# Earlier start and deeper overlap for a fused GCN-plus-LayerNorm kernel: split first loads, a double-buffered symmetric sum, transposes queued further ahead, and warm-up instructions

A Trainium2 kernel in raw Bass, reviewed for correctness before it was run.

## The reference

~~~python
import numpy as np
import jax
import jax.numpy as jnp
def _softmax(x, axis=-1):
    return jax.nn.softmax(x, axis=axis)
def _gelu(x):
    return jax.nn.gelu(x, approximate=True)
def _silu(x):
    return jax.nn.silu(x)
def _sigmoid(x):
    return jax.nn.sigmoid(x)
def _layernorm(x, axis=-1, eps=1e-05):
    m = jnp.mean(x, axis=axis, keepdims=True)
    v = jnp.var(x, axis=axis, keepdims=True)
    return (x - m) / jnp.sqrt(v + eps)
def _scatter_add(tgt, idx, src, axis=0):
    return tgt.at[idx].add(src)
def _segment_sum(src, seg, n):
    return jax.ops.segment_sum(src, seg, n)
kernel_name = 'mk_adj_resnorm_d1_adj_r2_5c7c2e'
def setup_inputs(seed: int=0):
    np.random.seed(seed)
    _w = jnp.asarray
    def _rec_inputs():
        import jax
        import jax.numpy as jnp
        _gk = jax.random.key(seed)
        x = 7.22e-05 + 1 * jax.random.normal(jax.random.fold_in(_gk, 1), (1354, 512), jnp.float32)
        _a = jax.random.bernoulli(jax.random.fold_in(_gk, 2), 0.0014771, (1354, 1354))
        _a = jnp.logical_or(_a, jnp.swapaxes(_a, -1, -2))
        _a = jnp.logical_or(_a, jnp.eye(1354, dtype=bool))
        _af = _a.astype(jnp.float32)
        _d = jnp.maximum(_af.sum(-1), 1.0) ** (-0.5)
        _af = _af * _d[..., :, None] * _d[..., None, :]
        adj = _af
        return (x, adj)
    x, adj = _rec_inputs()
    def _L0_gnn_setup():
        import jax, jax.numpy as jnp
        import numpy as np
        N = 4096
        D = 512
        def adjacent_mat(adj):
            adj = adj + jnp.eye(adj.shape[0], dtype=adj.dtype)
            deg = jnp.sum(adj, axis=1)
            dinv = jnp.where(deg > 0, deg ** (-0.5), 0.0).astype(adj.dtype)
            return dinv[:, None] * adj * dinv[None, :]
        key = jax.random.key(seed)
        k1, k2 = jax.random.split(key)
        x = jax.random.normal(k1, (N, D), dtype=jnp.float32)
        Coefficient2 = 1e-08 * jnp.ones((N, N), dtype=jnp.float32)
        A = jax.random.uniform(k2, (N, N), dtype=jnp.float32)
        return {'x': x, 'Coefficient2': Coefficient2, 'A': A}
    _L0_gnn_all = _L0_gnn_setup()
    _L0_gnn_in = {k: v for k, v in _L0_gnn_all.items() if k in ()}
    del _L0_gnn_all
    return {'x': x, 'adj': adj}
def reference(x, adj):
    import jax
    import jax.numpy as jnp
    def _L0_gnn_ref(x, Coefficient2, A):
        import jax, jax.numpy as jnp
        import numpy as np
        N = 4096
        D = 512
        def adjacent_mat(adj):
            adj = adj + jnp.eye(adj.shape[0], dtype=adj.dtype)
            deg = jnp.sum(adj, axis=1)
            dinv = jnp.where(deg > 0, deg ** (-0.5), 0.0).astype(adj.dtype)
            return dinv[:, None] * adj * dinv[None, :]
        A_c = jax.lax.stop_gradient(A)
        adj = adjacent_mat((A_c + A_c.T) * 0.5)
        y = Coefficient2 @ adj
        y = y @ x
        return y
    x = _layernorm(x + _L0_gnn_ref(x, adj, adj), axis=-1)
    return x
_drawn_inputs = setup_inputs
def setup_inputs(seed=0):
    import zlib
    import numpy as np
    out = dict(_drawn_inputs(seed))
    spreads = {}
    factors = {}
    for name, (base, spread) in spreads.items():
        noise = np.random.default_rng([zlib.crc32(name.encode()), seed]).standard_normal(out[name].shape)
        drawn = base * np.exp(spread * noise) if base else spread * noise
        out[name] = jnp.asarray(drawn.astype(out[name].dtype))
    for name, factor in factors.items():
        out[name] = (out[name] * factor).astype(out[name].dtype)
    return out
~~~

## The kernel before

This version passed the check below.

~~~python
import concourse.bass as bass
from concourse import mybir
from contextlib import ExitStack
def gcn_residual_layernorm_kernel(nc: bass.Bass, x: bass.AP, adj: bass.AP, out: bass.AP):
    fp32 = mybir.dt.float32
    f32r = mybir.dt.float32r
    ALU = mybir.AluOpType
    ACT = mybir.ActivationFunctionType
    P = 128
    N, D = x.shape
    NT = (N + P - 1) // P
    TAIL = N - (NT - 1) * P
    FULL = NT - 1
    G1 = 6
    G2 = NT - G1
    SW = G1 * P
    NBANK = 8
    TRB = (6, 7)
    NSPLIT = 4
    NX = 4
    EPS = 1e-5
    TINY = 1.17549435e-38
    TR = 4
    def rows(t):
        return TAIL if t == NT - 1 else P
    def bank2(m):
        return (6, 7, 0, 1, 2)[m - G1]
    def bank3(i):
        return (3 + i) % NBANK
    chunks = []
    chunks_after = []
    rowchunks_after = []
    for k in range(NT):
        for i in range(k, NT, TR):
            chunks.append(("row", k, i, min(i + TR, NT)))
        rowchunks_after.append(len(chunks))
        for i in range(k + 1, NT, TR):
            chunks.append(("col", k, i, min(i + TR, NT)))
        chunks_after.append(len(chunks))
    def step_chunks(k):
        return range(chunks_after[k - 1] if k else 0, chunks_after[k])
    N1, N2 = NT, 2 * NT
    NN = N2 + 2 * NT
    def split_half(n):
        i, h = divmod(n - N2, 2)
        return i, (0, G1) if h == 0 else (G1, NT)
    ctx = ExitStack()
    with ctx:
        def sb(name, shape, dt=fp32):
            return ctx.enter_context(nc.sbuf_tensor(name, shape, dt))
        def sem(name):
            return ctx.enter_context(nc.semaphore(name))
        A = sb("A", [P, NT, N])
        AT = sb("AT", [P, NT, N])
        w_hi = sb("w_hi", [P, NSPLIT, SW], f32r)
        w_lo = sb("w_lo", [P, NSPLIT, SW], f32r)
        v_hi = sb("v_hi", [P, NT, D], f32r)
        v_lo = sb("v_lo", [P, NT, D], f32r)
        xs = sb("xs", [P, NX, D])
        ident = sb("ident", [P, P])
        ident2 = sb("ident2", [P, P])
        deg2 = sb("deg2", [P, NT])
        degc = sb("degc", [P, NT])
        power = sb("power", [P, NT])
        dinv = sb("dinv", [P, NT])
        dinvh = sb("dinvh", [P, NT])
        mhalf = sb("mhalf", [P, 1])
        stats = sb("stats", [P, NT, 6])
        mv = sb("mv", [P, NT, 2])
        veps = sb("veps", [P, NT])
        rstd = sb("rstd", [P, NT])
        bank = [ctx.enter_context(nc.psum_tensor(f"bank{b}", [P, 512], fp32)) for b in range(NBANK)]
        strip_here = [sem(f"strip_here{k}") for k in range(NT)]
        tail_here = sem("tail_here")
        x_here = [sem(f"x_here{s}") for s in range(NX)]
        consts = sem("consts")
        fills = sem("fills")
        tr_done = sem("tr_done")
        tr_out = sem("tr_out")
        diag_done = sem("diag_done")
        s_done = sem("s_done")
        degc_done = sem("degc_done")
        pow_done = sem("pow_done")
        dinv_done = sem("dinv_done")
        hi_done = sem("hi_done")
        lo_done = sem("lo_done")
        z_hi = sem("z_hi")
        z_lo = sem("z_lo")
        mm_done = sem("mm_done")
        acc_done = sem("acc_done")
        dinvh_done = sem("dinvh_done")
        u_raw = sem("u_raw")
        u_hi = sem("u_hi")
        u_lo = sem("u_lo")
        res_done = sem("res_done")
        st_done = sem("st_done")
        ag_done = sem("ag_done")
        ve_done = sem("ve_done")
        rs_done = sem("rs_done")
        ln_done = sem("ln_done")
        out_done = [sem(f"out_done{s}") for s in range(NX)]
        block = ctx.enter_context(nc.Block())
        def wait_acc(eng, m):
            if m == G1 - 1:
                eng.wait_ge(mm_done, N1)
            elif m == NT - 1:
                eng.wait_ge(mm_done, N2)
            else:
                eng.wait_ge(acc_done, m + 1 if m < G1 else m)
        @block.sync
        def _(sp):
            def load_x(n):
                t = n % NT
                if n >= NX:
                    if n - NX < NT:
                        sp.wait_ge(z_hi, n - NX + 1)
                        sp.wait_ge(z_lo, n - NX + 1)
                    else:
                        j = n - NX - NT
                        sp.wait_ge(out_done[(n - NX) % NX], 16 * ((j // NX) + 1))
                sp.dma_start(xs[:rows(t), n % NX, :], x[t * P:t * P + rows(t), :]).then_inc(x_here[n % NX], 16)
            for k in range(NT):
                r, c = k * P, (k + 1) * P
                if k < FULL:
                    sp.dma_start(A[:, k, r:N], adj[r:c, r:N]).then_inc(strip_here[k], 16)
                if k + 1 < FULL:
                    sp.dma_start(A[:, k + 1:FULL, r:c],
                                 adj[c:FULL * P, r:c].rearrange("(t p) c -> p t c", p=P)).then_inc(strip_here[k], 16)
                if k == 0:
                    sp.dma_start(A[0:64, FULL, :], adj[FULL * P:FULL * P + 64, :]).then_inc(tail_here, 16)
                    sp.dma_start(A[64:TAIL, FULL, :], adj[FULL * P + 64:N, :]).then_inc(tail_here, 16)
                load_x(k)
            for n in range(NT, NT + NX):
                load_x(n)
            for i in range(NT):
                s = (NT + i) % NX
                sp.wait_ge(ln_done, i + 1)
                sp.dma_start(out[i * P:i * P + rows(i), :], xs[:rows(i), s, :]).then_inc(out_done[s], 16)
                if i + NX < NT:
                    load_x(NT + i + NX)
            for s in range(NX):
                sp.wait_ge(out_done[s], 16 * sum((NT + i) % NX == s for i in range(NT)))
        @block.gpsimd
        def _(pool):
            nc.gpsimd.memset(ident[:], 0.0).then_inc(fills, 1)
            nc.gpsimd.memset(ident2[:], 0.0).then_inc(fills, 1)
            pool.wait_ge(fills, 2)
            nc.gpsimd.affine_select(out=ident[:], in_=ident[:], compare_op=ALU.not_equal, fill=1.0, base=0,
                                    pattern=[[-1, P]], channel_multiplier=1).then_inc(consts, 1)
            nc.gpsimd.affine_select(out=ident2[:], in_=ident2[:], compare_op=ALU.not_equal, fill=2.0, base=0,
                                    pattern=[[-1, P]], channel_multiplier=1).then_inc(consts, 1)
            nc.gpsimd.memset(mhalf[:], -0.5).then_inc(consts, 1)
            pool.wait_ge(consts, 3)
            nc.gpsimd.memset(AT[64:P, FULL, :], 0.0).then_inc(consts, 1)
            pool.wait_ge(consts, 4)
            for k in range(NT):
                p, r = rows(k), k * P
                pool.wait_ge(tr_done, (chunks_after[k - 1] if k else 0) + 1)
                nc.gpsimd.tensor_tensor(A[:p, k, r:r + p], A[:p, k, r:r + p], ident2[:p, :p],
                                        ALU.add).then_inc(diag_done, 1)
                pool.wait_ge(degc_done, k + 1)
                nc.gpsimd.tensor_tensor(power[:p, k:k + 1], degc[:p, k:k + 1], mhalf[:p, :],
                                        ALU.pow).then_inc(pow_done, 1)
            for i in range(NT):
                p = rows(i)
                pool.wait_ge(ve_done, i + 1)
                nc.gpsimd.tensor_tensor(rstd[:p, i:i + 1], veps[:p, i:i + 1], mhalf[:p, :],
                                        ALU.pow).then_inc(rs_done, 1)
        def split_source(n):
            if n < N1:
                return A[:rows(n), n, 0:SW], rows(n), SW
            if n < N2:
                k = n - N1
                return A[:rows(k), k, SW:N], rows(k), N - SW
            i, (k0, k1) = split_half(n)
            return AT[:, k0:k1, i * P:i * P + rows(i)], P, (k1 - k0) * rows(i)
        def slot(w, n):
            src, p, width = split_source(n)
            dst = w[:p, n % NSPLIT, 0:width]
            if n >= N2:
                dst = dst.rearrange("p (k c) -> p k c", c=rows(split_half(n)[0]))
            return dst
        @block.scalar
        def _(act):
            def hi(n):
                if n < N1:
                    act.wait_ge(s_done, n + 1)
                if n >= NSPLIT:
                    act.wait_ge(mm_done, n - NSPLIT + 1)
                nc.scalar.activation(slot(w_hi, n), split_source(n)[0], ACT.Copy).then_inc(hi_done, 1)
            def u_high(m):
                act.wait_ge(mm_done, N1 + m + 1)
                if m < G1:
                    act.wait_ge(u_raw, m + 1)
                    nc.scalar.activation(v_hi[:, m, :], A[:, m, 0:D], ACT.Copy).then_inc(u_hi, 1)
                else:
                    p = rows(m)
                    wait_acc(act, m)
                    nc.scalar.activation(v_hi[:p, m, :], bank[bank2(m)][:p, :], ACT.Copy,
                                         scale=dinvh[:p, m:m + 1]).then_inc(u_hi, 1)
            act.wait_ge(consts, 4)
            for k in range(NT):
                for c in step_chunks(k):
                    kind, _, i0, i1 = chunks[c]
                    act.wait_ge(tr_done, c + 1)
                    src = bank[TRB[c % 2]]
                    if kind == "row":
                        w = min(i1 * P, N) - i0 * P
                        nc.scalar.activation(AT[:rows(k), k, i0 * P:i0 * P + w], src[:rows(k), 0:w],
                                             ACT.Copy).then_inc(tr_out, 1)
                        continue
                    r = rows(k)
                    full = min(i1, FULL)
                    if full > i0:
                        ins = nc.scalar.activation(AT[:, i0:full, k * P:(k + 1) * P],
                                                   src[:, 0:(full - i0) * P].rearrange("p (t c) -> p t c", c=P),
                                                   ACT.Copy)
                    if i1 == NT:
                        ins = nc.scalar.activation(AT[:TAIL, FULL, k * P:(k + 1) * P],
                                                   src[:TAIL, (FULL - i0) * P:(NT - i0) * P], ACT.Copy)
                    ins.then_inc(tr_out, 1)
                hi(k)
                p = rows(k)
                act.wait_ge(dinv_done, k + 1)
                act.wait_ge(x_here[k % NX], 16 * (k // NX + 1))
                nc.scalar.activation(v_hi[:p, k, :], xs[:p, k % NX, :], ACT.Copy,
                                     scale=dinv[:p, k:k + 1]).then_inc(z_hi, 1)
            for n in range(N1, N1 + 3):
                hi(n)
            act.wait_ge(dinvh_done, NT)
            for m in range(G1):
                wait_acc(act, m)
                nc.scalar.activation(A[:, m, 0:D], bank[m][:, :], ACT.Copy,
                                     scale=dinvh[:, m:m + 1]).then_inc(u_raw, 1)
            hi(N1 + 3)
            for n in range(N1 + 4, N2 + 3):
                hi(n)
                if n - N1 - 4 < G1:
                    u_high(n - N1 - 4)
            for m in range(G1, NT):
                u_high(m)
            for n in range(N2 + 3, NN):
                hi(n)
        @block.vector
        def _(dve):
            def lo(n):
                dve.wait_ge(hi_done, n + 1)
                if n >= NSPLIT:
                    dve.wait_ge(mm_done, n - NSPLIT + 1)
                nc.vector.tensor_tensor(slot(w_lo, n), split_source(n)[0], slot(w_hi, n).bitcast(fp32),
                                        ALU.subtract).then_inc(lo_done, 1)
            def u_low(m):
                p = rows(m)
                dve.wait_ge(u_hi, m + 1)
                if m < G1:
                    nc.vector.tensor_tensor(v_lo[:, m, :], A[:, m, 0:D], v_hi[:, m, :].bitcast(fp32),
                                            ALU.subtract).then_inc(u_lo, 1)
                else:
                    nc.vector.scalar_tensor_tensor(v_lo[:p, m, :], bank[bank2(m)][:p, :], dinvh[:p, m:m + 1],
                                                   v_hi[:p, m, :].bitcast(fp32), ALU.mult,
                                                   ALU.subtract).then_inc(u_lo, 1)
            def finish(i):
                p, s = rows(i), (NT + i) % NX
                dve.wait_ge(mm_done, N2 + 2 * i + 2)
                dve.wait_ge(x_here[s], 16 * ((NT + i) // NX + 1))
                nc.vector.tensor_tensor(xs[:p, s, :], bank[bank3(i)][:p, :], xs[:p, s, :],
                                        ALU.add).then_inc(res_done, 1)
                dve.wait_ge(res_done, i + 1)
                nc.vector.bn_stats(stats[:p, i, :], xs[:p, s, :]).then_inc(st_done, 1)
                dve.wait_ge(st_done, i + 1)
                nc.vector.bn_aggr(mv[:p, i, :], stats[:p, i, :]).then_inc(ag_done, 1)
                dve.wait_ge(ag_done, i + 1)
                nc.vector.tensor_scalar(veps[:p, i:i + 1], mv[:p, i, 1:2], EPS, None, ALU.add).then_inc(ve_done, 1)
                dve.wait_ge(rs_done, i + 1)
                nc.vector.tensor_scalar(xs[:p, s, :], xs[:p, s, :], mv[:p, i, 0:1], rstd[:p, i:i + 1],
                                        ALU.subtract, ALU.mult).then_inc(ln_done, 1)
            for k in range(NT):
                p = rows(k)
                dve.wait_ge(tr_out, rowchunks_after[k])
                dve.wait_ge(diag_done, k + 1)
                dve.wait_ge(tr_done, chunks_after[k])
                nc.vector.scalar_tensor_tensor(A[:p, k, :], A[:p, k, :], 1.0, AT[:p, k, :], ALU.mult, ALU.add,
                                               accum_out=deg2[:p, k:k + 1]).then_inc(s_done, 1)
                dve.wait_ge(s_done, k + 1)
                nc.vector.tensor_scalar(degc[:p, k:k + 1], deg2[:p, k:k + 1], 0.5, TINY, ALU.mult,
                                        ALU.max).then_inc(degc_done, 1)
                lo(k)
                dve.wait_ge(pow_done, k + 1)
                nc.vector.scalar_tensor_tensor(dinv[:p, k:k + 1], deg2[:p, k:k + 1], 0.0, power[:p, k:k + 1],
                                               ALU.is_gt, ALU.mult).then_inc(dinv_done, 1)
                dve.wait_ge(z_hi, k + 1)
                nc.vector.scalar_tensor_tensor(v_lo[:p, k, :], xs[:p, k % NX, :], dinv[:p, k:k + 1],
                                               v_hi[:p, k, :].bitcast(fp32), ALU.mult, ALU.subtract).then_inc(z_lo, 1)
                nc.vector.tensor_scalar(dinvh[:p, k:k + 1], dinv[:p, k:k + 1], 0.5, None,
                                        ALU.mult).then_inc(dinvh_done, 1)
            dve.wait_ge(dinvh_done, NT)
            for n in range(N1, N1 + 4):
                lo(n)
            for n in range(N1 + 4, N2 + 3):
                lo(n)
                if n - N1 - 4 < G1:
                    u_low(n - N1 - 4)
            for m in range(G1, NT):
                u_low(m)
            done = 0
            for n in range(N2 + 3, NN):
                lo(n)
                if (n - N2) % 2 == 0:
                    finish(done)
                    done += 1
            while done < NT:
                finish(done)
                done += 1
        @block.tensor
        def _(pe):
            def transposes(c):
                kind, k, i0, i1 = chunks[c]
                if c >= 2:
                    pe.wait_ge(tr_out, c - 1)
                dst = bank[TRB[c % 2]]
                for i in range(i0, i1):
                    at = (i - i0) * P
                    if kind == "row":
                        src, p, w = A[:rows(i), i, k * P:k * P + rows(k)], rows(k), rows(i)
                    else:
                        src, p, w = A[:rows(k), k, i * P:i * P + rows(i)], rows(i), rows(k)
                    last = nc.tensor.transpose(dst[:p, at:at + w], src, ident[:w, :w])
                last.then_inc(tr_done, 1)
            def product(n, dst, col, k, first, last):
                p, m = rows(k), dst.shape[0]
                hi = w_hi[:p, n % NSPLIT, col:col + m]
                lo = w_lo[:p, n % NSPLIT, col:col + m]
                nc.tensor.matmul(dst, lo, v_hi[:p, k, :], start=first, stop=False)
                nc.tensor.matmul(dst, hi, v_lo[:p, k, :], start=False, stop=False)
                return nc.tensor.matmul(dst, hi, v_hi[:p, k, :], start=False, stop=last)
            def step_transposes(k):
                if k < FULL:
                    pe.wait_ge(strip_here[k], 32 if k + 1 < FULL else 16)
                return list(step_chunks(k))
            pe.wait_ge(consts, 1)
            for k in range(2):
                todo = step_transposes(k)
                if k == 0:
                    pe.wait_ge(tail_here, 32)
                for c in todo:
                    transposes(c)
            for k in range(NT):
                todo = step_transposes(k + 2) if k + 2 < NT else []
                pe.wait_ge(hi_done, k + 1)
                pe.wait_ge(lo_done, k + 1)
                pe.wait_ge(z_hi, k + 1)
                pe.wait_ge(z_lo, k + 1)
                for m in range(G1):
                    if todo:
                        transposes(todo.pop(0))
                    ins = product(k, bank[m][:, :], m * P, k, k == 0, k == NT - 1)
                    if k == NT - 1 and m < G1 - 1:
                        ins.then_inc(acc_done, 1)
                ins.then_inc(mm_done, 1)
            for k in range(NT):
                n = N1 + k
                pe.wait_ge(hi_done, n + 1)
                pe.wait_ge(lo_done, n + 1)
                for m in range(G1, NT):
                    if k == 0:
                        if bank2(m) in TRB:
                            pe.wait_ge(tr_out, len(chunks))
                        else:
                            pe.wait_ge(u_raw, bank2(m) + 1)
                    ins = product(n, bank[bank2(m)][:rows(m), :], (m - G1) * P, k, k == 0, k == NT - 1)
                    if k == NT - 1 and m < NT - 1:
                        ins.then_inc(acc_done, 1)
                ins.then_inc(mm_done, 1)
            for n in range(N2, NN):
                i, (k0, k1) = split_half(n)
                pe.wait_ge(hi_done, n + 1)
                pe.wait_ge(lo_done, n + 1)
                if k0 == 0:
                    if bank3(i) in (3, 4, 5) and i < NBANK:
                        pe.wait_ge(u_raw, bank3(i) + 1)
                    elif i < NBANK:
                        pe.wait_ge(u_lo, NT)
                    else:
                        pe.wait_ge(res_done, i - NBANK + 1)
                for k in range(k0, k1):
                    if i == 0:
                        pe.wait_ge(u_lo, k + 1)
                    ins = product(n, bank[bank3(i)][:rows(i), :], (k - k0) * rows(i), k, k == 0, k == NT - 1)
                ins.then_inc(mm_done, 1)
_INS = ["x", "adj"]
def kernel(**inputs):
    import numpy as _np
    import concourse.bacc as _bacc
    from concourse import mybir as _mybir
    from concourse.bass_utils import run_bass_kernel_spmd as _run
    nc = _bacc.Bacc("TRN2", target_bir_lowering=False, num_devices=1)
    arrays, args = {}, []
    for name in _INS:
        a = _np.ascontiguousarray(inputs[name])
        arrays[f"in_{name}"] = a
        args.append(nc.dram_tensor(f"in_{name}", a.shape, _mybir.dt.from_np(a.dtype), kind="ExternalInput").ap())
    shape = inputs["x"].shape
    args.append(nc.dram_tensor("out", shape, _mybir.dt.from_np(_np.dtype("float32")), kind="ExternalOutput").ap())
    gcn_residual_layernorm_kernel(nc, *args)
    r = _run(nc, [arrays], core_ids=[0])
    return r.results[0]["out"]
~~~

## The change

The change shortens the start of the kernel and keeps TensorE fed. The first column strip and first row arrive in smaller DMAs, on four semaphores that are waited for separately, and warm-up matmuls and one early activation run while the data is in flight. The symmetric sum now goes into a two-slot buffer `S` in two column halves, so the hi/lo split of the first 768 columns can begin before the second half is summed. GpSimd copies the second half back into `A` for the second product pass. Transposes for later steps are drawn from one `pending` queue, one per product slot, instead of exactly two steps ahead.

~~~diff
--- before.py
+++ after.py
@@ -18,8 +18,10 @@
     TRB = (6, 7)
     NSPLIT = 4
     NX = 4
     EPS = 1e-5
+    WARM = 12
+    TR_SLOT = 2
     TINY = 1.17549435e-38
     TR = 4
     def rows(t):
         return TAIL if t == NT - 1 else P
@@ -30,10 +32,11 @@
     chunks = []
     chunks_after = []
     rowchunks_after = []
     for k in range(NT):
-        for i in range(k, NT, TR):
-            chunks.append(("row", k, i, min(i + TR, NT)))
+        cuts = sorted({*range(k, NT, TR)} if k else {*range(0, G1, TR), *range(G1, NT, TR)}) + [NT]
+        for i0, i1 in zip(cuts, cuts[1:]):
+            chunks.append(("row", k, i0, i1))
         rowchunks_after.append(len(chunks))
         for i in range(k + 1, NT, TR):
             chunks.append(("col", k, i, min(i + TR, NT)))
         chunks_after.append(len(chunks))
@@ -50,16 +53,18 @@
             return ctx.enter_context(nc.sbuf_tensor(name, shape, dt))
         def sem(name):
             return ctx.enter_context(nc.semaphore(name))
         A = sb("A", [P, NT, N])
+        S = sb("S", [P, 2, N])
         AT = sb("AT", [P, NT, N])
         w_hi = sb("w_hi", [P, NSPLIT, SW], f32r)
         w_lo = sb("w_lo", [P, NSPLIT, SW], f32r)
         v_hi = sb("v_hi", [P, NT, D], f32r)
         v_lo = sb("v_lo", [P, NT, D], f32r)
         xs = sb("xs", [P, NX, D])
         ident = sb("ident", [P, P])
         ident2 = sb("ident2", [P, P])
+        sums = sb("sums", [P, NT, 2])
         deg2 = sb("deg2", [P, NT])
         degc = sb("degc", [P, NT])
         power = sb("power", [P, NT])
         dinv = sb("dinv", [P, NT])
@@ -70,9 +75,13 @@
         veps = sb("veps", [P, NT])
         rstd = sb("rstd", [P, NT])
         bank = [ctx.enter_context(nc.psum_tensor(f"bank{b}", [P, 512], fp32)) for b in range(NBANK)]
         strip_here = [sem(f"strip_here{k}") for k in range(NT)]
+        first_here = [sem(f"first_here{j}") for j in range(4)]
         tail_here = sem("tail_here")
+        warm_done = sem("warm_done")
+        kept = sem("kept")
+        deg_done = sem("deg_done")
         x_here = [sem(f"x_here{s}") for s in range(NX)]
         consts = sem("consts")
         fills = sem("fills")
         tr_done = sem("tr_done")
@@ -118,18 +127,28 @@
                     else:
                         j = n - NX - NT
                         sp.wait_ge(out_done[(n - NX) % NX], 16 * ((j // NX) + 1))
                 sp.dma_start(xs[:rows(t), n % NX, :], x[t * P:t * P + rows(t), :]).then_inc(x_here[n % NX], 16)
-            for k in range(NT):
+            def blocks(t0, t1):
+                return A[:, t0:t1, 0:P], adj[t0 * P:t1 * P, 0:P].rearrange("(t p) c -> p t c", p=P)
+            sp.dma_start(*blocks(0, TR)).then_inc(first_here[0], 16)
+            sp.dma_start(*blocks(TR, G1)).then_inc(first_here[1], 16)
+            sp.dma_start(A[:, 0, P:SW], adj[0:P, P:SW]).then_inc(first_here[1], 16)
+            sp.dma_start(*blocks(G1, FULL)).then_inc(first_here[2], 16)
+            sp.dma_start(A[0:64, FULL, 0:P], adj[FULL * P:FULL * P + 64, 0:P]).then_inc(first_here[3], 16)
+            sp.dma_start(A[64:TAIL, FULL, 0:P], adj[FULL * P + 64:N, 0:P]).then_inc(first_here[3], 16)
+            sp.dma_start(A[:, 0, SW:N], adj[0:P, SW:N]).then_inc(first_here[3], 16)
+            load_x(0)
+            for k in range(1, NT):
                 r, c = k * P, (k + 1) * P
+                if k == 1:
+                    sp.dma_start(A[0:64, FULL, P:N], adj[FULL * P:FULL * P + 64, P:N]).then_inc(tail_here, 16)
+                    sp.dma_start(A[64:TAIL, FULL, P:N], adj[FULL * P + 64:N, P:N]).then_inc(tail_here, 16)
                 if k < FULL:
                     sp.dma_start(A[:, k, r:N], adj[r:c, r:N]).then_inc(strip_here[k], 16)
                 if k + 1 < FULL:
                     sp.dma_start(A[:, k + 1:FULL, r:c],
                                  adj[c:FULL * P, r:c].rearrange("(t p) c -> p t c", p=P)).then_inc(strip_here[k], 16)
-                if k == 0:
-                    sp.dma_start(A[0:64, FULL, :], adj[FULL * P:FULL * P + 64, :]).then_inc(tail_here, 16)
-                    sp.dma_start(A[64:TAIL, FULL, :], adj[FULL * P + 64:N, :]).then_inc(tail_here, 16)
                 load_x(k)
             for n in range(NT, NT + NX):
                 load_x(n)
             for i in range(NT):
@@ -160,16 +179,19 @@
                                         ALU.add).then_inc(diag_done, 1)
                 pool.wait_ge(degc_done, k + 1)
                 nc.gpsimd.tensor_tensor(power[:p, k:k + 1], degc[:p, k:k + 1], mhalf[:p, :],
                                         ALU.pow).then_inc(pow_done, 1)
+                pool.wait_ge(s_done, 2 * k + 2)
+                pool.wait_ge(tr_done, chunks_after[k])
+                nc.gpsimd.tensor_copy(A[:p, k, SW:N], S[:p, k % 2, SW:N]).then_inc(kept, 1)
             for i in range(NT):
                 p = rows(i)
                 pool.wait_ge(ve_done, i + 1)
                 nc.gpsimd.tensor_tensor(rstd[:p, i:i + 1], veps[:p, i:i + 1], mhalf[:p, :],
                                         ALU.pow).then_inc(rs_done, 1)
         def split_source(n):
             if n < N1:
-                return A[:rows(n), n, 0:SW], rows(n), SW
+                return S[:rows(n), n % 2, 0:SW], rows(n), SW
             if n < N2:
                 k = n - N1
                 return A[:rows(k), k, SW:N], rows(k), N - SW
             i, (k0, k1) = split_half(n)
@@ -183,9 +205,11 @@
         @block.scalar
         def _(act):
             def hi(n):
                 if n < N1:
-                    act.wait_ge(s_done, n + 1)
+                    act.wait_ge(s_done, 2 * n + 1)
+                elif n < N2:
+                    act.wait_ge(kept, n - N1 + 1)
                 if n >= NSPLIT:
                     act.wait_ge(mm_done, n - NSPLIT + 1)
                 nc.scalar.activation(slot(w_hi, n), split_source(n)[0], ACT.Copy).then_inc(hi_done, 1)
             def u_high(m):
@@ -197,30 +221,37 @@
                     p = rows(m)
                     wait_acc(act, m)
                     nc.scalar.activation(v_hi[:p, m, :], bank[bank2(m)][:p, :], ACT.Copy,
                                          scale=dinvh[:p, m:m + 1]).then_inc(u_hi, 1)
+            def evacuate(c):
+                kind, k, i0, i1 = chunks[c]
+                act.wait_ge(tr_done, c + 1)
+                src = bank[TRB[c % 2]]
+                if kind == "row":
+                    w = min(i1 * P, N) - i0 * P
+                    nc.scalar.activation(AT[:rows(k), k, i0 * P:i0 * P + w], src[:rows(k), 0:w],
+                                         ACT.Copy).then_inc(tr_out, 1)
+                    return
+                full = min(i1, FULL)
+                if full > i0:
+                    ins = nc.scalar.activation(AT[:, i0:full, k * P:(k + 1) * P],
+                                               src[:, 0:(full - i0) * P].rearrange("p (t c) -> p t c", c=P),
+                                               ACT.Copy)
+                if i1 == NT:
+                    ins = nc.scalar.activation(AT[:TAIL, FULL, k * P:(k + 1) * P],
+                                               src[:TAIL, (FULL - i0) * P:(NT - i0) * P], ACT.Copy)
+                ins.then_inc(tr_out, 1)
             act.wait_ge(consts, 4)
+            nc.scalar.activation(AT[:, 0, 0:1], ident[:, 0:1], ACT.Copy).then_inc(warm_done, 1)
+            act.wait_ge(warm_done, 1)
             for k in range(NT):
-                for c in step_chunks(k):
-                    kind, _, i0, i1 = chunks[c]
-                    act.wait_ge(tr_done, c + 1)
-                    src = bank[TRB[c % 2]]
-                    if kind == "row":
-                        w = min(i1 * P, N) - i0 * P
-                        nc.scalar.activation(AT[:rows(k), k, i0 * P:i0 * P + w], src[:rows(k), 0:w],
-                                             ACT.Copy).then_inc(tr_out, 1)
-                        continue
-                    r = rows(k)
-                    full = min(i1, FULL)
-                    if full > i0:
-                        ins = nc.scalar.activation(AT[:, i0:full, k * P:(k + 1) * P],
-                                                   src[:, 0:(full - i0) * P].rearrange("p (t c) -> p t c", c=P),
-                                                   ACT.Copy)
-                    if i1 == NT:
-                        ins = nc.scalar.activation(AT[:TAIL, FULL, k * P:(k + 1) * P],
-                                                   src[:TAIL, (FULL - i0) * P:(NT - i0) * P], ACT.Copy)
-                    ins.then_inc(tr_out, 1)
+                todo = list(step_chunks(k))
+                early = rowchunks_after[k] - (chunks_after[k - 1] if k else 0) + 1
+                for c in todo[:early]:
+                    evacuate(c)
                 hi(k)
+                for c in todo[early:]:
+                    evacuate(c)
                 p = rows(k)
                 act.wait_ge(dinv_done, k + 1)
                 act.wait_ge(x_here[k % NX], 16 * (k // NX + 1))
                 nc.scalar.activation(v_hi[:p, k, :], xs[:p, k % NX, :], ACT.Copy,
@@ -275,14 +306,25 @@
                 nc.vector.tensor_scalar(xs[:p, s, :], xs[:p, s, :], mv[:p, i, 0:1], rstd[:p, i:i + 1],
                                         ALU.subtract, ALU.mult).then_inc(ln_done, 1)
             for k in range(NT):
                 p = rows(k)
-                dve.wait_ge(tr_out, rowchunks_after[k])
-                dve.wait_ge(diag_done, k + 1)
-                dve.wait_ge(tr_done, chunks_after[k])
-                nc.vector.scalar_tensor_tensor(A[:p, k, :], A[:p, k, :], 1.0, AT[:p, k, :], ALU.mult, ALU.add,
-                                               accum_out=deg2[:p, k:k + 1]).then_inc(s_done, 1)
-                dve.wait_ge(s_done, k + 1)
+                if k >= 2:
+                    dve.wait_ge(kept, k - 1)
+                for h, (c0, c1) in enumerate(((0, SW), (SW, N))):
+                    if k == 0:
+                        dve.wait_ge(tr_out, 2 if h == 0 else rowchunks_after[0])
+                    else:
+                        dve.wait_ge(tr_out, rowchunks_after[k])
+                    dve.wait_ge(diag_done, k + 1)
+                    if k == 0:
+                        dve.wait_ge(first_here[1 + 2 * h], 32 + 16 * h)
+                    nc.vector.scalar_tensor_tensor(S[:p, k % 2, c0:c1], A[:p, k, c0:c1], 1.0, AT[:p, k, c0:c1],
+                                                   ALU.mult, ALU.add,
+                                                   accum_out=sums[:p, k, h:h + 1]).then_inc(s_done, 1)
+                dve.wait_ge(s_done, 2 * k + 2)
+                nc.vector.tensor_tensor(deg2[:p, k:k + 1], sums[:p, k, 0:1], sums[:p, k, 1:2],
+                                        ALU.add).then_inc(deg_done, 1)
+                dve.wait_ge(deg_done, k + 1)
                 nc.vector.tensor_scalar(degc[:p, k:k + 1], deg2[:p, k:k + 1], 0.5, TINY, ALU.mult,
                                         ALU.max).then_inc(degc_done, 1)
                 lo(k)
                 dve.wait_ge(pow_done, k + 1)
@@ -332,28 +374,40 @@
                 lo = w_lo[:p, n % NSPLIT, col:col + m]
                 nc.tensor.matmul(dst, lo, v_hi[:p, k, :], start=first, stop=False)
                 nc.tensor.matmul(dst, hi, v_lo[:p, k, :], start=False, stop=False)
                 return nc.tensor.matmul(dst, hi, v_hi[:p, k, :], start=False, stop=last)
-            def step_transposes(k):
-                if k < FULL:
-                    pe.wait_ge(strip_here[k], 32 if k + 1 < FULL else 16)
-                return list(step_chunks(k))
+            def next_transposes():
+                c = pending.pop(0)
+                k = chunks[c][1]
+                if c == chunks_after[k - 1]:
+                    pe.wait_ge(strip_here[k], 32 if k + 1 < FULL else 16) if k < FULL else None
+                    if k == 1:
+                        pe.wait_ge(tail_here, 32)
+                transposes(c)
             pe.wait_ge(consts, 1)
-            for k in range(2):
-                todo = step_transposes(k)
-                if k == 0:
-                    pe.wait_ge(tail_here, 32)
-                for c in todo:
-                    transposes(c)
+            for _ in range(WARM):
+                nc.tensor.matmul(bank[0][:, 0:P], ident[:, :], ident[:, :], start=True, stop=True)
+            for c in step_chunks(0):
+                if c == 0:
+                    pe.wait_ge(first_here[0], 16)
+                elif c == 1:
+                    pe.wait_ge(first_here[1], 32)
+                elif c == 2:
+                    pe.wait_ge(first_here[2], 16)
+                elif c == 3:
+                    pe.wait_ge(first_here[3], 48)
+                transposes(c)
+            pending = list(range(chunks_after[0], len(chunks)))
             for k in range(NT):
-                todo = step_transposes(k + 2) if k + 2 < NT else []
+                while pending and chunks[pending[0]][1] <= k:
+                    next_transposes()
                 pe.wait_ge(hi_done, k + 1)
                 pe.wait_ge(lo_done, k + 1)
                 pe.wait_ge(z_hi, k + 1)
                 pe.wait_ge(z_lo, k + 1)
                 for m in range(G1):
-                    if todo:
-                        transposes(todo.pop(0))
+                    if pending and k * G1 + m >= TR_SLOT:
+                        next_transposes()
                     ins = product(k, bank[m][:, :], m * P, k, k == 0, k == NT - 1)
                     if k == NT - 1 and m < G1 - 1:
                         ins.then_inc(acc_done, 1)
                 ins.then_inc(mm_done, 1)
~~~

## The check

The check is the build for the chip, then a run in the instruction-level simulator with its race detector on. The run must end, and the outputs must be finite and agree with the reference within bounds. The ways it can end:

A. it passes
B. a data race: two accesses to the same memory (SBUF, PSUM or DRAM) that nothing orders, a PSUM bank conflict among them
C. a semaphore race: a wait that different increments can meet, or an increment or clear that is not ordered with a wait and can change what the wait sees
D. deadlock or hang: instructions wait on each other for ever, whether the build finds the cycle, the simulator stops, or the run times out
E. NaN or inf turns up in an output or on the way
F. wrong values: finite, but they differ from the reference by more than the check allows
G. a read of memory that was never written or still holds another tile's data, or an access out of bounds
H. the build refuses the kernel: no space, an operand or instruction that the hardware rules do not allow, or a check of the builder such as low-precision accumulation
I. the chip stops the program with an error

## The review, before the run

Sizes: N=1354, NT=11, TAIL=74, FULL=10, SW=768. Chunks per step are 7,6,5,4,4,4,3,2,2,2,1, so `chunks_after` is 7,13,18,22,26,30,33,35,37,39,40.

**Deadlock through the transpose queue (least trusted).** PE now runs ahead by queue position. It issues these chunks inside its product steps:
- step 0: 7–10
- step 1: 11–18
- step 2: 19–24
- step 3: 25–30
- step 4: 31–36
- step 5: 37–39

Chunk c needs chunk c-2 evacuated (`pe.wait_ge(tr_out, c - 1)`). ScalarE's `hi(k)` and VectorE's `lo(k)` need `mm_done >= k-3`. The tightest cases:
- Chunk 36 in step 4 needs chunk 34 evacuated. Step 7's two chunks are both "early", so only step 6 must be finished, which needs `mm_done >= 3`. The count is 4.
- Chunk 39 in step 5 needs chunk 37, which follows `hi(8)`, `lo(8)` and `v_hi(8)`. These need `mm_done >= 5`, and PE in step 5 has signalled exactly 5.
- `hi(9)` needs 6, but chunks 37 and 38 are evacuated before it.

There is no cycle, though step 5 has no slack.

SyncE: strip k' follows `load_x(k'-1)`, which waits for z of step k'-5. Strip 9 is wanted in step 5 and needs z(4), which is available.

Step 0: ScalarE evacuates chunks 0–4, then waits `s_done >= 1`. VectorE needs only `tr_out >= 2`, `diag_done >= 1` and `first_here[1] >= 32`. PE can finish chunks 5 and 6 with `tr_out` at 5.

**`S` reuse.**
- Before step k overwrites slot k%2, `kept >= k-1` covers GpSimd's copy of step k-2.
- ScalarE's read in `hi(k-2)` is covered by `hi_done`, which `lo(k-2)` waited on.
- `lo(k-2)` itself precedes in VectorE order, and `s_done` and `deg_done` of step k-1 are waited on afterwards.

**`A` write-back.** GpSimd writes `A[k, SW:N]` after `s_done >= 2k+2` and `tr_done >= chunks_after[k]`.
- Row k of `A` is transposed only in steps ≤ k, so no later PE read sees the sum.
- Phase 2 `hi(n)` waits `kept >= n-N1+1`, and `lo(n)` follows through `hi_done`.
- `u_raw` writes columns 0:512, disjoint from 768 onward. PE's `acc_done` follows every transpose and every `S` computation.

**Diagonal.** The first row chunk of each step still contains block (k,k), and the add waits for that chunk. VectorE waits `diag_done`.

**Loads.**
- Row 0 is covered by `blocks(0,TR)`, `P:SW` and `SW:N`.
- Column 0 is covered by the three `blocks` loads and the two tail pieces.
- PE waits 16, 32, 16 and 48 on `first_here`, the full total each time; column chunks 4–6 come after all four.
- `tail_here` is waited on at the first chunk of step 1, the next reader of the tail.
- Each strip's wait of 32, or 16 for strip 9, matches its DMAs.

**VectorE inputs.** For k=0, `tr_out >= 2` gives `AT[0, 0:768]` because the cuts are 0,4,6,10. `rowchunks_after[0]` = 4 gives the rest. For k≥1 the row-chunk count covers the earlier column chunks that fill the left of `AT[k]`.

**PSUM.** Banks 6 and 7 alternate with a two-chunk distance. Warm-up writes bank 0 only, and PE later restarts it with `start=True`. No other engine reads it before the phase 1 result. The widest chunk is 512 fp32, one bank, the limit the Trainium skill's PSUM page gives.

**Warm activation.** It writes `AT[:, 0, 0:1]`, waits `warm_done`, and chunk 0 overwrites it.

**Space.** About 209.6 KB per partition against about 208 KiB (224 KiB less 16 KiB scratch, the Trainium skill's SBUF page). It fits with roughly 3 KB left. Semaphores number around 52.

**Legality and numerics.** GpSimd touches SBUF only. The degree is the sum of two half sums, each in its own `sums` column and waited on before the add. Products are unchanged, and no unwritten partition is read because row 10 uses 74 partitions and `AT[64:P, FULL]` is still zeroed.

Chances: A 88%, B 4%, C 1%, D 3%, E 0.5%, F 1%, G 0.5%, H 1.5%, I 0.5%.

Forecast: A.

## The result

The version passed the check.

## An earlier try

An earlier version of this change deadlocked:

~~~text
DeadlockException: Deadlock detected!
simulate(): machine quiescent with 12 timeline(s) still parked — deadlock:
  core 0 I-1087: parked on SemWait { wait: SyncWait { sync_type: semaphore, id: 134, ant_name: Some("z_hi"), wait_mode: sem_ge_imm, wait_value: Some(2), wait_reg: None }, receive_overhead_ns: 12 }
  core 0 I-183: parked on SemWait { wait: SyncWait { sync_type: semaphore, id: 125, ant_name: Some("tr_done"), wait_mode: sem_ge_imm, wait_value: Some(13), wait_reg: None }, receive_overhead_ns: 35 }
  core 0 I-185: parked on DeviceAcquire { device: Engine { engine: Pool, component: WAIT_STAGE }, role: OTHER, parts: DeviceParts { mask: 65535, mode: 0 } }
  core 0 I-187: parked on DeviceAcquire { device: Engine { engine: Pool, component: WAIT_STAGE }, role: OTHER, parts: DeviceParts { mask: 65535, mode: 0 } }
  core 0 I-189: parked on DeviceAcquire { device: Engine { engine: Pool, component: WAIT_STAGE }, role: OTHER, parts: DeviceParts { mask: 65535, mode: 0 } }
  core 0 I-305: parked on SemWait { wait: SyncWait { sync_type: semaphore, id: 125, ant_name: Some("tr_done"), wait_mode: sem_ge_imm, wait_value: Some(12), wait_reg: None }, receive_overhead_ns: 8 }
[cut]
~~~

From that version to this one:

~~~diff
--- before.py
+++ after.py
@@ -398,6 +398,8 @@
                 transposes(c)
             pending = list(range(chunks_after[0], len(chunks)))
             for k in range(NT):
+                while pending and chunks[pending[0]][1] <= k:
+                    next_transposes()
                 pe.wait_ge(hi_done, k + 1)
                 pe.wait_ge(lo_done, k + 1)
                 pe.wait_ge(z_hi, k + 1)
~~~

## Which parts matter

Each of these was run through the same check:

- the change without its part at lines 187 to 223 (from `act.wait_ge(s_done, n + 1)`) of the kernel before: failed with a data race ("RaceCondition: Single-core race (core 0) / READ(S) without proper synchronization with prior op WRITE(S) which is DVE instruction #9, but this READ is only synchronized with DVE instructions through #7. / Prior Instruction I-556 : DVE TensorScalarPtr wait:S[diag_done]>=2 out=[dt.float32@S_set+1354:[[2708, 128], [1, 768]], dt.float32@sums_set+2:[[22, 128], [1, 1]]] in=[dt.float32@A_set+1354:[[14894, 128], [1, 768]], 1, dt.float32@AT_set+1354:[[14894, 128], [1, 768]]] op0=AluOpType.mult reverse0=False op1=AluOpType.add reverse1=False apply_transpose=False ")
- the change without its part at lines 279 to 355 (from `dve.wait_ge(tr_out, rowchunks_after[k])`) of the kernel before: deadlocked ("DeadlockException: Deadlock detected! / simulate(): machine quiescent with 16 timeline(s) still parked — deadlock: /   core 0 I-171: parked on SemWait { wait: SyncWait { sync_type: semaphore, id: 125, ant_name: Some("tr_done"), wait_mode: sem_ge_imm, wait_value: Some(1), wait_reg: None }, receive_overhead_ns: 35 }")

## Why

The earlier try settles the riskiest place, the order of transposes on TensorE.

Step 1 owns chunks 7–12. Step 0's products draw only at slots `k * G1 + m >= TR_SLOT`, which with `TR_SLOT = 2` gives four: 7–10. In the earlier try TensorE then stood in step 1 at the wait on `z_hi`, parked with value 2. Chunks 11 and 12 came later in its own order, inside the `m` loop. ScalarE stood in step 1 at the evacuation of chunk 11, parked on `tr_done` value 12. Its `v_hi` activation, which raises `z_hi` to 2, came later in its order. TensorE waited for ScalarE and ScalarE for TensorE. GpSimd's park on `tr_done` value 13 is the wait before its copy of step 1 and follows from the same missing chunks.

The added lines `while pending and chunks[pending[0]][1] <= k:` / `next_transposes()` put chunks 11 and 12 ahead of the waits. Chunk 11 needs chunk 9 out and chunk 12 needs chunk 10 out. Both are among the four that ScalarE evacuates before `hi(1)`, so the step moves on.

The product slots of steps 1 to 5 draw 13–18, 19–24, 25–30, 31–36 and 37–39. The last is tight. Chunk 39 needs chunk 37 out, which follows `hi(8)`, and that needs `mm_done` at 5, just what TensorE has signalled when it enters step 5. Drawing chunk 39 in step 4 would close a cycle by this count (not run).

The second risk is the changed meaning of `s_done`, now raised twice per step. `act.wait_ge(s_done, 2 * n + 1)` asks for the first half of step n. With the ScalarE part left out the wait stays at `n + 1`, so `hi(1)` waits for 2, which step 0's two halves already supply. The race report names a write of `S` at offset 1354, slot 1, columns 0–767, waiting `diag_done` at 2: VectorE's first half of step 1. VectorE issues eight instructions in step 0, so #9 is that write. The report does not print the reader, but `hi(1)` is a read of that half which this wait leaves uncovered.

Before step k overwrites its slot of `S`, `dve.wait_ge(kept, k - 1)` covers GpSimd's copy of step k-2, `lo(k-2)` having waited for `hi_done` covers ScalarE's read, and VectorE's waits on `s_done` and `deg_done` in step k-1 cover its own read in `lo(k-2)`. GpSimd's overwrite of `A[:p, k, SW:N]` rests on `pool.wait_ge(s_done, 2 * k + 2)`, since the second half of the sum reads those columns, and on `pool.wait_ge(tr_done, chunks_after[k])`, since the column transposes of step k read that row too. Phase 2 reads `A` after `act.wait_ge(kept, n - N1 + 1)`. None of these was removed alone.

The third risk is the split first load. SyncE's loop now starts at 1, so `strip_here[0]` is never raised. The run without lines 279–355 restores both the old VectorE loop and the old `step_transposes`, which waits on `strip_here[0]`. GpSimd's park on `tr_done` value 1 fits TensorE never finishing chunk 0. In this version TensorE waits for 16, 32, 16 and 48 on `first_here`, each the full total of its DMAs.

The left-out parts are bundles. They do not show that each line inside them is needed, and nothing printed measures whether the start became faster.

## On a chip

The pass shows order and values in the simulator only. The TensorE page of the Trainium skill says the clock gate follows a free-running activity window of about 3.4 µs, so whether the twelve `WARM` matmuls help, and how exact the f32r products are on a chip, is shown by nothing here.

## The review in hindsight

The forecast was right. The step that decided it was the chunk table, with "step 1: 11–18": that range is true only because the `while` loop issues 11 and 12 on top of the six slots. The checks of `s_done >= 1` in step 0 and of the `kept` chain on `S` and `A` were also sound.

There is one real gap. The review called chunks 36 and 39 "the tightest cases" and never traced the entry to step 1, where TensorE must issue 11 and 12 before it waits on `z_hi`. That is where the earlier try deadlocked. The position of the `while` loop above `pe.wait_ge(hi_done, k + 1)`, against ScalarE evacuating all of step 1 before its `v_hi` activation, would have shown that these two lines carry the design. The review's "no cycle" was correct, but its written proof left that boundary out.

The review also did not write out the `2 * n + 1` threshold for later steps, which the race run, though it left out a bundle, points to as load-bearing.

## What to carry to other kernels

When work is drawn from a queue at fixed slots, count what is left at each step boundary, and check that it is issued before the engine waits on a result that needs it. When a producer starts to raise a semaphore twice per step, recompute every consumer's threshold: an old `n + 1` can be met by earlier steps' increments. When loads move to new semaphores, find every wait on the old ones.
